# Folded query projection moved into the first scoring pass, with the GpSimd setup reordered around it

A Trainium2 kernel in raw Bass, reviewed for correctness before it was run.

## The reference

~~~python
import numpy as np
import jax
import jax.numpy as jnp
def _softmax(x, axis=-1):
    return jax.nn.softmax(x, axis=axis)
def _gelu(x):
    return jax.nn.gelu(x, approximate=True)
def _silu(x):
    return jax.nn.silu(x)
def _sigmoid(x):
    return jax.nn.sigmoid(x)
def _layernorm(x, axis=-1, eps=1e-05):
    m = jnp.mean(x, axis=axis, keepdims=True)
    v = jnp.var(x, axis=axis, keepdims=True)
    return (x - m) / jnp.sqrt(v + eps)
def _scatter_add(tgt, idx, src, axis=0):
    return tgt.at[idx].add(src)
def _segment_sum(src, seg, n):
    return jax.ops.segment_sum(src, seg, n)
kernel_name = 'mk_flamingo_gated_d1_seqx_r8_ae7838'
def setup_inputs(seed: int=0):
    np.random.seed(seed)
    _w = jnp.asarray
    def _rec_inputs():
        import jax
        import jax.numpy as jnp
        _rk = jax.random.key(seed)
        x = 7.22e-05 + 1 * jax.random.normal(jax.random.fold_in(_rk, 1), (1, 1024, 128), jnp.float32)
        _lenS = 1024 - jax.random.randint(jax.random.fold_in(_rk, 7), (1,), 0, max(1, 1024 // 4) + 1, jnp.int32)
        _lenS2 = 6404 - jax.random.randint(jax.random.fold_in(_rk, 8), (1,), 0, max(1, 6404 // 4) + 1, jnp.int32)
        _ctx_1024P = jax.random.normal(jax.random.fold_in(_rk, 11), (1, 16, 128), jnp.float32)
        _ctx_1024c = jax.random.dirichlet(jax.random.fold_in(_rk, 511), 0.3 * jnp.ones((16,), jnp.float32), (1, 6404))
        _ctx_1024t = jnp.einsum('bsk,bkd->bsd', _ctx_1024c, _ctx_1024P)
        _ctx_1024t = _ctx_1024t * jax.lax.rsqrt(jnp.mean(jnp.square(_ctx_1024t)) + 1e-12) * 0.953939
        ctx_1024 = 4.13588e-05 + 0.999923 * (_ctx_1024t + 0.3 * jax.random.normal(jax.random.fold_in(_rk, 611), (1, 6404, 128), jnp.float32))
        _g = jax.random.normal(jax.random.fold_in(_rk, 9001), (2, 1), jnp.float32)
        _g = jnp.sign(_g) * jnp.maximum(jnp.abs(_g), 1.0) + (_g == 0) * 1.0
        g_xattn = _g[0]
        g_ffn = _g[1]
        return (x, ctx_1024, g_xattn, g_ffn)
    x, ctx_1024, g_xattn, g_ffn = _rec_inputs()
    def _L0_xattn_setup():
        import jax, jax.numpy as jnp
        import numpy as np
        N_HEAD = 16
        key = jax.random.key(seed)
        ks = jax.random.split(key, 5)
        b, l, d = (4, 256, 128)
        dh = d // N_HEAD
        return {'q': jax.random.normal(ks[0], (b, l, d), dtype=jnp.float32), 'kv': jax.random.normal(ks[1], (b, l, d), dtype=jnp.float32), 'Wq': jax.random.normal(ks[2], (d, d), dtype=jnp.float32) * 0.02, 'Wkv': jax.random.normal(ks[3], (2 * dh, d), dtype=jnp.float32) * 0.02, 'Wc': jax.random.normal(ks[4], (d, d), dtype=jnp.float32) * 0.02}
    _L0_xattn_all = _L0_xattn_setup()
    _L0_xattn_in = {k: v for k, v in _L0_xattn_all.items() if k in ('Wq', 'Wkv', 'Wc')}
    del _L0_xattn_all
    def _L0_ffn_setup():
        import jax, jax.numpy as jnp
        import numpy as np
        N_EMBD = 128
        N_EXPERTS = 8
        TOP_K = 2
        CAPACITY_FACTOR = 1.25
        key = jax.random.key(seed)
        ks = jax.random.split(key, 8)
        B, T, C, E, H = (8, 256, N_EMBD, N_EXPERTS, 4 * N_EMBD)
        w = lambda k, shape: jax.random.normal(k, shape, jnp.float32) * 0.02
        return {'x': jax.random.normal(ks[0], (B, T, C), jnp.float32), 'rW1': w(ks[1], (C, H)), 'rb1': jnp.zeros((H,), jnp.float32), 'rW2': w(ks[2], (H, H)), 'rb2': jnp.zeros((H,), jnp.float32), 'rW3': w(ks[3], (H, E)), 'rb3': jnp.zeros((E,), jnp.float32), 'eW1': w(ks[4], (E, C, H)), 'eb1': jnp.zeros((E, H), jnp.float32), 'eW2': w(ks[5], (E, H, C)), 'eb2': jnp.zeros((E, C), jnp.float32)}
    _L0_ffn_all = _L0_ffn_setup()
    _L0_ffn_in = {k: v for k, v in _L0_ffn_all.items() if k in ('rW1', 'rb1', 'rW2', 'rb2', 'rW3', 'rb3', 'eW1', 'eb1', 'eW2', 'eb2')}
    del _L0_ffn_all
    return {'x': x, 'ctx_1024': ctx_1024, 'g_xattn': g_xattn, 'g_ffn': g_ffn, 'L0_xattn_Wq': _L0_xattn_in['Wq'], 'L0_xattn_Wkv': _L0_xattn_in['Wkv'], 'L0_xattn_Wc': _L0_xattn_in['Wc'], 'L0_ffn_rW1': _L0_ffn_in['rW1'], 'L0_ffn_rb1': _L0_ffn_in['rb1'], 'L0_ffn_rW2': _L0_ffn_in['rW2'], 'L0_ffn_rb2': _L0_ffn_in['rb2'], 'L0_ffn_rW3': _L0_ffn_in['rW3'], 'L0_ffn_rb3': _L0_ffn_in['rb3'], 'L0_ffn_eW1': _L0_ffn_in['eW1'], 'L0_ffn_eb1': _L0_ffn_in['eb1'], 'L0_ffn_eW2': _L0_ffn_in['eW2'], 'L0_ffn_eb2': _L0_ffn_in['eb2']}
def reference(x, ctx_1024, g_xattn, g_ffn, L0_xattn_Wq, L0_xattn_Wkv, L0_xattn_Wc, L0_ffn_rW1, L0_ffn_rb1, L0_ffn_rW2, L0_ffn_rb2, L0_ffn_rW3, L0_ffn_rb3, L0_ffn_eW1, L0_ffn_eb1, L0_ffn_eW2, L0_ffn_eb2):
    import jax
    import jax.numpy as jnp
    def _L0_xattn_ref(q, kv, Wq, Wkv, Wc):
        import jax, jax.numpy as jnp
        import numpy as np
        N_HEAD = 16
        b, l, d = q.shape
        h = N_HEAD
        dh = d // h
        qp = jnp.einsum('bld,ed->ble', q, Wq)
        scores = jnp.einsum('bld,bmd->blm', qp, kv)
        idx = jnp.argmax(scores, axis=-1)
        mem = jnp.take_along_axis(kv, idx[..., None], axis=1)
        mkv = jnp.einsum('bld,ed->ble', mem, Wkv)
        mk, mv = jnp.split(mkv, 2, axis=-1)
        qh = qp.reshape(b, l, h, dh).transpose(0, 2, 1, 3)
        scale = 1.0 / np.sqrt(dh).astype(np.float32)
        logits = jnp.einsum('bhld,bmd->bhlm', qh, mk) * scale
        attn = jax.nn.softmax(logits, axis=-1)
        out = jnp.einsum('bhlm,bmd->bhld', attn, mv)
        out = out.transpose(0, 2, 1, 3).reshape(b, l, d)
        return jnp.einsum('bld,ed->ble', out, Wc)
    def _L0_ffn_ref(x, rW1, rb1, rW2, rb2, rW3, rb3, eW1, eb1, eW2, eb2):
        import jax, jax.numpy as jnp
        import numpy as np
        N_EMBD = 128
        N_EXPERTS = 8
        TOP_K = 2
        CAPACITY_FACTOR = 1.25
        B, T, C = x.shape
        E = rb3.shape[0]
        k = TOP_K
        capacity = int(T / E * CAPACITY_FACTOR)
        h = jax.nn.relu(x @ rW1 + rb1)
        h = jax.nn.relu(h @ rW2 + rb2)
        scales = jax.nn.softmax(h @ rW3 + rb3, axis=-1)
        topk_scales, topk_experts = jax.lax.top_k(scales, k)
        e_flat = topk_experts.reshape(B, T * k)
        onehot = jax.nn.one_hot(e_flat, E, dtype=jnp.int32)
        pos_excl = jnp.cumsum(onehot, axis=1) - onehot
        pos = jnp.take_along_axis(pos_excl, e_flat[..., None], axis=-1)[..., 0]
        keep = pos < capacity
        pos_c = jnp.where(keep, pos, capacity)
        b_idx = jnp.broadcast_to(jnp.arange(B)[:, None], (B, T * k))
        x_rep = jnp.repeat(x, k, axis=1)
        dispatched = jnp.zeros((E, B, capacity, C), x.dtype)
        dispatched = dispatched.at[e_flat, b_idx, pos_c].set(jnp.where(keep[..., None], x_rep, 0.0), mode='drop')
        hh = jax.nn.relu(jnp.einsum('ebnc,ech->ebnh', dispatched, eW1) + eb1[:, None, None, :])
        eout = jnp.einsum('ebnh,ehc->ebnc', hh, eW2) + eb2[:, None, None, :]
        gathered = eout[e_flat, b_idx, pos_c]
        gathered = jnp.where(keep[..., None], gathered, 0.0).reshape(B, T, k, C)
        out = jnp.sum(topk_scales[..., None] * gathered, axis=2)
        return out
    x = x + jnp.tanh(g_xattn[0]) * _L0_xattn_ref(_layernorm(x, axis=-1), ctx_1024, L0_xattn_Wq, L0_xattn_Wkv, L0_xattn_Wc)
    x = x + jnp.tanh(g_ffn[0]) * _L0_ffn_ref(_layernorm(x, axis=-1), L0_ffn_rW1, L0_ffn_rb1, L0_ffn_rW2, L0_ffn_rb2, L0_ffn_rW3, L0_ffn_rb3, L0_ffn_eW1, L0_ffn_eb1, L0_ffn_eW2, L0_ffn_eb2)
    return x
_drawn_inputs = setup_inputs
def setup_inputs(seed=0):
    import zlib
    import numpy as np
    out = dict(_drawn_inputs(seed))
    spreads = {'L0_ffn_rb1': (0.0, 0.8),
     'L0_ffn_rb2': (0.0, 0.744),
     'L0_ffn_rb3': (0.0, 0.539),
     'L0_ffn_eb1': (0.0, 0.8),
     'L0_ffn_eb2': (0.0, 0.8)}
    factors = {'ctx_1024': 2.842,
     'L0_xattn_Wq': 8.0,
     'L0_xattn_Wkv': 3.074,
     'L0_ffn_rW1': 7.707,
     'L0_ffn_rW2': 8.0,
     'L0_ffn_rW3': 6.71,
     'L0_ffn_eW1': 8.0,
     'L0_ffn_eW2': 7.899}
    for name, (base, spread) in spreads.items():
        noise = np.random.default_rng([zlib.crc32(name.encode()), seed]).standard_normal(out[name].shape)
        drawn = base * np.exp(spread * noise) if base else spread * noise
        out[name] = jnp.asarray(drawn.astype(out[name].dtype))
    for name, factor in factors.items():
        out[name] = (out[name] * factor).astype(out[name].dtype)
    return out
~~~

## The kernel before

This version passed the check below.

Parts that the change does not touch are left out, as marked.

~~~python
from contextlib import ExitStack
import concourse.bass as bass
from concourse import mybir
F32 = mybir.dt.float32
F32R = mybir.dt.float32r
U32 = mybir.dt.uint32
ALU = mybir.AluOpType
ACT = mybir.ActivationFunctionType
AX = mybir.AxisListType
P = 128
D = 128
TOK = 1024
NT = TOK // P
M = 6404
PAIRS = M // 2
NKV = -(-PAIRS // P)
TAIL = PAIRS - (NKV - 1) * P
H, DH = 16, 8
HALF = 512
NL = TOK // HALF
SCALE = 1.0 / (DH ** 0.5)
EPS = 1e-5
HID = 4 * D
KH = HID // P
E, TOPK = 8, 2
CAP = int(TOK / E * 1.25)
SLOTS = E * CAP
NS = SLOTS // P
NG, GH = 4, 4
RS = 32
W = 256
NQ = TOK // W
TQ = W // P
HB = HALF // W
NCH = 8
CH_ENDS = [2 * -(-PAIRS * (c + 1) // (2 * NCH)) for c in range(NCH)]
CHUNKS = [(0 if c == 0 else CH_ENDS[c - 1], CH_ENDS[c]) for c in range(NCH)]
CHUNK = max(e - b for b, e in CHUNKS)
MID = CHUNKS[NCH // 2][0]
NKG = -(-PAIRS // HALF)
LOWEST = -3.0e38
LEAD = 5
FAR = 16384.0
def program(nc, x, ctx_mem, g_xattn, g_ffn, Wq, Wkv, Wc, rW1, rb1, rW2, rb2, rW3, rb3, eW1, eb1, eW2, eb2, out):
# ... lines 45 to 48 left out
    with ExitStack() as stack:
        def sb(name, shape, dt=F32):
            return stack.enter_context(nc.sbuf_tensor(name, shape, dt))
        def sem(name):
            return stack.enter_context(nc.semaphore(name))
        ps = stack.enter_context(nc.psum_tensor("ps", [P, 8 * HALF], F32))
# ... lines 55 to 61 left out
        C_WQ, C_WC, C_WKV, C_B, C_ROW = 0, 128, 256, 272, 320
# ... lines 63 to 82 left out
        def sba(name, shape, dt=F32):
            return attention.enter_context(nc.sbuf_tensor(name, shape, dt))
# ... lines 85 to 97 left out
        with ExitStack() as early:
            gain = early.enter_context(nc.sbuf_tensor("gain", [P, 3, CHUNK], F32))
            q_nat = early.enter_context(nc.sbuf_tensor("q_nat", [P, NT, D], F32))
            q_a = early.enter_context(nc.sbuf_tensor("q_a", [P, HALF], F32R))
            q_x = early.enter_context(nc.sbuf_tensor("q_x", [P, HALF], F32))
# ... lines 103 to 169 left out
        with ExitStack() as hidden:
            h1 = hidden.enter_context(nc.sbuf_tensor("h1", [P, KH, TOK], F32))
            h2 = hidden.enter_context(nc.sbuf_tensor("h2", [P, KH, TOK], F32))
# ... lines 173 to 240 left out
        KV_PIECE = 5
# ... lines 242 to 273 left out
        HIDDEN_AT = {0: [(1, 0), (1, 1)], 1: [(1, 2)], 2: [(1, 3)], 3: [(2, 0)], 6: [(2, 1)], 7: [(2, 2)]}
# ... lines 275 to 287 left out
        def _(sp):
            sp.dma_start(x_sb[:], xf.rearrange("(t p) d -> p t d", p=P)).then_inc(s_x, 16)
            for j in range(5):
                rows = kv_pairs[j * KV_PIECE * P:(j + 1) * KV_PIECE * P, :]
                sp.dma_start(kv_nat[:, j * KV_PIECE:(j + 1) * KV_PIECE].rearrange("p t two d -> p t (two d)"),
                             rows.rearrange("(t p) d -> p t d", p=P)).then_inc(s_kv[j], 16)
            sp.dma_start(kv_nat[0:TAIL, NKV - 1].rearrange("p two d -> p (two d)"),
                         kv_pairs[(NKV - 1) * P:PAIRS, :]).then_inc(s_kv[5], 16)
            sp.dma_start(rw1_sb[:], rW1).then_inc(s_w, 16)
            sp.dma_start(rw2_sb[:], rW2.rearrange("(k p) n -> p k n", p=P)).then_inc(s_w, 16)
# ... lines 298 to 314 left out
        def _(pool):
            n = [0]
            def link(ins):
                n[0] += 1
                ins.then_inc(s_pool, 1)
                pool.wait_ge(s_pool, n[0])
            link(pool.memset(ident[:], 0.0))
            pool.affine_select(out=ident[:], in_=ident[:], compare_op=ALU.not_equal, fill=1.0, base=0,
                               pattern=[[-1, P]], channel_multiplier=1).then_inc(s_const, 1)
            link(pool.memset(ones[:], 1.0))
            pool.affine_select(out=below[:], in_=ones[:], compare_op=ALU.is_gt, fill=0.0, base=0,
                               pattern=[[1, P]], channel_multiplier=-1).then_inc(s_const, 1)
            link(pool.memset(minus_half[:], -0.5))
            for j in range(6):
                pool.wait_ge(s_kv[j], 16)
                r, tiles = (P, slice(j * KV_PIECE, (j + 1) * KV_PIECE)) if j < 5 else (TAIL, slice(NKV - 1, NKV))
                pool.tensor_tensor(kv_nat[0:r, tiles, 1, :], kv_nat[0:r, tiles, 1, :], kv_nat[0:r, tiles, 0, :],
                                   ALU.subtract).then_inc(s_kd, 1)
                if j == 0:
                    pool.wait_ge(s_ve, 1)
                    pool.tensor_tensor(rstd[:], var_eps[:], minus_half[:], ALU.pow).then_inc(s_rstd, 1)
            link(pool.iota(iota8_i[:], pattern=[[1, E]], base=0, channel_multiplier=0))
            pool.tensor_copy(iota8[:], iota8_i[:]).then_inc(s_const, 1)
            link(pool.memset(not_earlier[:], 0.0))
            link(pool.affine_select(out=not_earlier[:], in_=not_earlier[:], compare_op=ALU.is_gt, fill=-FAR,
                                    base=0, pattern=[[-1, P]], channel_multiplier=1))
            link(pool.iota(iota_i[:], pattern=[[1, P]], base=1, channel_multiplier=0))
            link(pool.tensor_copy(iota1[:], iota_i[:]))
            link(pool.tensor_scalar(thr[:], iota1[:, 0:NS], float(P), -float(P), ALU.mult, ALU.add))
            link(pool.iota(part_i[:], pattern=[[0, 1]], base=0, channel_multiplier=1))
            link(pool.tensor_copy(rr[:], part_i[:]))
            for j in range(1, GH):
                link(pool.tensor_scalar(ge[:, j:j + 1], rr[:], float(RS), -float(RS), ALU.is_ge, ALU.mult))
                link(pool.tensor_tensor(rr[:], rr[:], ge[:, j:j + 1], ALU.add))
            for k, r in enumerate((DH, 2 * DH, 3 * DH, 3 * DH + 2)):
                link(pool.tensor_scalar(ge[:, 4 + k:5 + k], rr[:], float(r), None, ALU.is_ge))
            link(pool.tensor_tensor(q_low[:], ge[:, 4:5], ge[:, 5:6], ALU.subtract))
            link(pool.tensor_tensor(k_low[:], ge[:, 5:6], ge[:, 6:7], ALU.subtract))
            link(pool.tensor_tensor(k_one[:], ge[:, 6:7], ge[:, 7:8], ALU.subtract))
            link(pool.tensor_scalar(q_sgn[:], q_low[:], -2.0, 1.0, ALU.mult, ALU.add))
            link(pool.tensor_scalar(k_sgn[:], k_low[:], -2.0, 1.0, ALU.mult, ALU.add))
            link(pool.memset(wq_rep[:], 0.0))
            pool.memset(wk_rep[:], 0.0).then_inc(s_const, 1)
            link(pool.memset(first[:], 0.0))
            link(pool.memset(seen_f[:], 0.0))
            link(pool.memset(hits_a[:], 0.0))
            pool.memset(v_ext[:], 0.0)
            pool.memset(kd_blk[:].bitcast(F32), 0.0)
            def low_queries(k):
                g, half = k // NL, k % NL
                pool.wait_ge(s_qa, k + 1)
                pool.tensor_tensor(q_rows[:, g, half * HALF:(half + 1) * HALF], q_x[:], q_a[:].bitcast(F32), ALU.add
                                   ).then_inc(s_q4u, 1)
            def index_of(i):
                link(pool.tensor_copy(at_f[:], at[:, i % 2:i % 2 + 1]))
                pool.wait_ge(s_dot, i + 1)
                link(pool.tensor_scalar(odd[:], dot[:, i % 2:i % 2 + 1], 0.0, None, ALU.is_gt))
                link(pool.tensor_scalar(idxf[:, i:i + 1], at_f[:], 2.0, odd[:, 0:1], ALU.mult, ALU.add))
                if i:
                    pool.wait_ge(s_row, i)
                pool.tensor_scalar(diag[:], ident[:], idxf[:, i:i + 1], None, ALU.mult).then_inc(s_diag, 1)
            def own_row(i):
                pool.wait_ge(s_rowc, i + 1)
                if i:
                    pool.wait_ge(s_hits, i)
                pool.tensor_tensor(own[:], id_row[:, i * P:(i + 1) * P], not_earlier[:], ALU.add).then_inc(s_own, 1)
            def first_of(i):
                pool.wait_ge(s_hits, i + 1)
                link(pool.tensor_tensor(hits_a[:, i:i + 1], hits_a[:, i:i + 1], hits_b[:, i:i + 1], ALU.add))
                link(pool.tensor_scalar(first[:, i:i + 1], hits_a[:, i:i + 1], 0.0, None, ALU.is_equal))
                pool.tensor_tensor(seen_f[:, i + 1:i + 2], seen_f[:, i:i + 1], first[:, i:i + 1], ALU.add
                                   ).then_inc(s_first, 1)
                pool.wait_ge(s_first, i + 1)
            for i in range(NT):
                if i >= 1:
                    low_queries(i - 1)
                if i >= 2:
                    own_row(i - 2)
                if i >= 1:
                    index_of(i - 1)
                if i >= 2:
                    first_of(i - 2)
                if i == NT - 1:
                    own_row(i - 1)
                b2 = i % 2
                pool.wait_ge(s_at, i + 1)
                pool.indirect_dma_start(out=pair[:, b2, :], out_offset=None, in_=kv_pairs,
                                        in_offset=bass.IndirectOffsetOnAxis(ap=at[:, b2:b2 + 1], axis=0)
                                        ).then_inc(s_pair[b2], 16)
                pool.wait_ge(s_pair[b2], 16 * (i // 2 + 1))
                link(pool.tensor_tensor(pair[:, b2, D:], pair[:, b2, D:], pair[:, b2, 0:D], ALU.subtract))
                pool.wait_ge(s_qn, NL)
                pool.tensor_tensor(pair[:, b2, 0:D], pair[:, b2, D:], q_nat[:, i, :], ALU.mult).then_inc(s_dots, 1)
            index_of(NT - 1)
            first_of(NT - 2)
            own_row(NT - 1)
            first_of(NT - 1)
            low_queries(NT - 1)
            pool.wait_ge(s_dots, NT)
            pool.wait_ge(s_q4u, NT)
            pool.wait_ge(s_scu, NT * NCH)
            pool.memset(k_blk[:].bitcast(F32), 0.0).then_inc(s_kz, 1)
            def gather(T):
                pool.wait_ge(s_idxc, 1)
                for t in range(T):
                    if t >= 4:
                        pool.wait_ge(s_mT, t - 3)
                    pool.indirect_dma_start(out=mem[:, t, :], out_offset=None, in_=kv,
                                            in_offset=bass.IndirectOffsetOnAxis(ap=row_u[:, t:t + 1], axis=0)
                                            ).then_inc(s_mem[t % 4], 16)
            by_count(pool, gather)
            for half in range(NL):
                pool.wait_ge(s_ve, half + 2)
                t = slice(4 * half, 4 * half + 4)
                pool.tensor_tensor(rstd[:, t], var_eps[:, t], minus_half[:, t], ALU.pow).then_inc(s_rstd, 1)
            pool.wait_ge(s_x1, NT)
            link(pool.iota(tok1_i8[:], pattern=[[P, NT]], base=1, channel_multiplier=1))
# ... lines 432 to 434 left out
            pool.sem_inc(s_tok, 1)
            pool.wait_ge(s_xh, NL)
            pool.tensor_tensor(xn_lo[:], xn[:], xn_hi[:], ALU.subtract).then_inc(s_xl, 1)
            link(pool.iota(tok1_i[:], pattern=[[1, TOK]], base=1, channel_multiplier=0))
            pool.tensor_copy(tok1_row[:], tok1_i[:]).then_inc(s_tok, 1)
        @block.scalar
        def _(act):
            act.dma_start(wq_nat[:], Wq).then_inc(s_wql, 16)
            act.dma_start(wkv_nat[:], Wkv).then_inc(s_small, 16)
            act.dma_start(wc_nat[:], Wc).then_inc(s_small, 16)
            act.dma_start(bias_nat[0:E * KH, :], eb1.rearrange("e (k p) -> (e k) p", p=P)).then_inc(s_small, 16)
            act.dma_start(bias_nat[E * KH:E * KH + KH, :], rb1.rearrange("(k p) -> k p", p=P)).then_inc(s_small, 16)
            act.dma_start(bias_nat[E * KH + KH:E * KH + 2 * KH, :], rb2.rearrange("(k p) -> k p", p=P)).then_inc(s_small, 16)
            act.dma_start(row10[0:1, 0:E], rb3.rearrange("(a e) -> a e", a=1)).then_inc(s_small, 16)
            act.dma_start(row10[0:1, E:E + 1], g_xattn.rearrange("(a e) -> a e", a=1)).then_inc(s_small, 16)
            act.dma_start(row10[0:1, E + 1:E + 2], g_ffn.rearrange("(a e) -> a e", a=1)).then_inc(s_small, 16)
            act.dma_start(bias_nat[E * KH + 2 * KH:, :], eb2).then_inc(s_small, 16)
            act.wait_ge(s_cT, 1)
            act.copy(consts[:, 0:D], ps[:, 3 * HALF:3 * HALF + D]).then_inc(s_cs, 1)
            def round_kv(jobs):
                for k in jobs:
                    g, part = divmod(k, 2)
                    act.wait_ge(s_kvT, k + 1)
                    cols = slice(g * HALF, min((g + 1) * HALF, PAIRS))
                    act.copy(kvt_hi[part][:, cols], ps[:, (6 + part) * HALF:(6 + part) * HALF + cols.stop - cols.start]
                             ).then_inc(s_khi, 1)
            round_kv(turns(-1))
            for n in range(NL):
                act.wait_ge(s_xT, n + 1)
                act.copy(xnT[:, n * HALF:(n + 1) * HALF], bank(4 + n)).then_inc(s_xTs, 1)
            for n in range(NL):
                act.wait_ge(s_qp, n + 1)
                act.copy(q_hi[:, n * HALF:(n + 1) * HALF], bank(4 + n)).then_inc(s_qhi, 1)
            round_kv(turns(0))
            for n in range(NL):
                act.wait_ge(s_qnp, n + 1)
                act.copy(q_nat[:, 4 * n:4 * n + 4, :], bank(4 + n).rearrange("p (t e) -> p t e", t=4)).then_inc(s_qn, 1)
            def index_row(i):
                act.wait_ge(s_row, i + 1)
                act.copy(id_row[:, i * P:(i + 1) * P], ps[:, 6 * HALF:6 * HALF + P]).then_inc(s_rowc, 1)
            def side_jobs(i):
                if i >= 2:
                    index_row(i - 2)
                act.wait_ge(s_q4, i)
                if i >= 2:
                    act.wait_ge(s_q4u, i - 1)
                act.activation(q_x[:], bank(7), ACT.Identity, scale=q_low[:, 0:1])
                act.activation(q_a[:], bank(7), ACT.Identity, scale=q_sgn[:, 0:1]).then_inc(s_qa, 1)
            for i in range(NT):
                for c, (start, end) in enumerate(CHUNKS):
                    if i == 0 and c:
                        round_kv(turns(c))
                    m = i * NCH + c
                    act.wait_ge(s_scd, m + 1)
                    if m >= 3:
                        act.wait_ge(s_scu, m - 2)
                    b = (2 * (m % 3) + 1) * HALF
                    act.activation(gain[:, m % 3, 0:end - start], ps[:, b:b + end - start], ACT.Relu).then_inc(s_rl, 1)
                    if c == 2 and i >= 1:
                        side_jobs(i)
                if i == 0:
                    act.wait_ge(s_cT, 2)
                    act.copy(consts[:, D:C_ROW + 10], ps[:, 7 * HALF + D:7 * HALF + C_ROW + 10]).then_inc(s_cs, 1)
                    act.wait_ge(s_cs, 2)
                    act.activation(gates[:], consts[:, C_ROW + E:C_ROW + E + 2], ACT.Tanh).then_inc(s_cs, 1)
                    act.wait_ge(s_const, 4)
                    act.copy(wk_rep[:, :, 0:3 * DH].rearrange("p j (r d) -> p j r d", r=3),
                             consts[:, C_WKV:C_WKV + DH].unsqueeze(1).unsqueeze(1).broadcast_to([P, GH, 3, DH])
                             ).then_inc(s_cs, 1)
                    act.copy(wq_rep[:, :, 0:3 * DH].rearrange("p h (r d) -> p h r d", r=3),
                             consts[:, C_WQ:C_WQ + D].rearrange("p (h d) -> p h d", h=H).unsqueeze(2)
                             .broadcast_to([P, H, 3, DH])).then_inc(s_cs, 1)
            side_jobs(NT)
            index_row(NT - 1)
            def hidden_rows(layer, half, k):
                src, done, to, c = ((s_h1, s_h1s, h1, C_B + E * KH) if layer == 1 else
                                    (s_h2, s_h2s, h2, C_B + E * KH + KH))
                n = KH * half + k
                act.wait_ge(src, n + 1)
                act.activation(to[:, k, half * HALF:(half + 1) * HALF], bank(n % 4), ACT.Relu,
                               bias=consts[:, c + k:c + k + 1]).then_inc(done, 1)
            def attention_act(T):
                for t in range(T + 1):
                    if t < T:
                        act.wait_ge(s_mT, t + 1)
                        act.copy(memT[:, t * P:(t + 1) * P], ps[:, (t % 2) * HALF:(t % 2) * HALF + P]).then_inc(s_mTs, 1)
                    if t:
                        act.wait_ge(s_mkv, t)
# ... lines 523 to 525 left out
                        act.activation(k_a[:, (t - 1) % 2, :], ps[:, b * HALF:b * HALF + P], ACT.Identity,
                                       scale=k_sgn[:, 0:1], bias=k_one[:, 0:1]).then_inc(s_ka, 1)
                act.wait_ge(s_kdp, 1)
                act.activation(kd_a[:, 0:T * P // 2], ps[:, 0:T * P // 2], ACT.Identity, scale=k_sgn[:, 0:1]
# ... lines 530 to 539 left out
                def copy_av(group):
                    q, g = divmod(group, NG)
                    act.wait_ge(s_avd, (group + 1) * T)
                    if q >= 2:
                        act.wait_ge(s_avT, TQ * (q - 1))
                    act.copy(av[:, q % 2, g, :], ps[:, 6 * HALF:6 * HALF + W]).then_inc(s_avc, 1)
                for period in range(1, NQ + 2):
                    for s in range(steps):
# ... lines 548 to 550 left out
                        if period >= 2 and s >= 3 and (s - 3) % 4 == 0 and (s - 3) // 4 < TQ:
                            act.wait_ge(s_attT, TQ * (period - 2) + (s - 3) // 4 + 1)
                            act.copy(attT[:], ps[:, 7 * HALF:7 * HALF + P]).then_inc(s_attTs, 1)
                        take = jobs_at(T, (period - 1) * steps + s) if period <= NQ else ()
                        for m in take[:1]:
                            rise_of(m)
                        if period <= NQ:
# ... lines 558 to 560 left out
                            for b in range(GH // HB):
                                act.wait_ge(s_lg, n + 1)
                                act.activation(probs[:, u % 2, b * HB:(b + 1) * HB, :], bank(4 + n % 2), ACT.Exp,
                                               scale=SCALE).then_inc(s_ex, 1)
                                n += 1
                        for m in take[1:]:
# ... lines 567 to 570 left out
                        if period == NQ + 1 and s == 0:
                            act.wait_ge(s_xT, NL + 1)
                            act.copy(xnT[:, 0:HALF], bank(4)).then_inc(s_xTs, 1)
                        if period == NQ + 1 and s == 3:
                            for layer, k in HIDDEN_AT[s - 1]:
                                hidden_rows(layer, 0, k)
            by_count(act, attention_act)
            act.wait_ge(s_x1, NT)
            act.copy(xn_hi[:, 0:4, :], xn[:, 0:4, :]).then_inc(s_xh, 1)
            hidden_rows(2, 0, 3)
            act.wait_ge(s_xT, NL + 2)
            act.copy(xnT[:, HALF:], bank(5)).then_inc(s_xTs, 1)
            for k in range(KH):
                hidden_rows(1, 1, k)
            act.copy(xn_hi[:, 4:, :], xn[:, 4:, :]).then_inc(s_xh, 1)
            for k in range(KH):
                hidden_rows(2, 1, k)
            act.wait_ge(s_m8, 1)
            act.activation(e8[:], below_top[:], ACT.Exp).then_inc(s_e8, 1)
            for b in range(3):
                w = min(HALF, SLOTS - b * HALF)
                act.wait_ge(s_tr, b + 1)
                act.copy(tok_of[:, b * HALF:b * HALF + w], ps[:, b * HALF:b * HALF + w]).then_inc(s_trc, 1)
            for b in range(3):
                w = min(HALF, SLOTS - b * HALF)
                act.wait_ge(s_putu, (b + 1) * NT)
                act.copy(dT[:, b * HALF:b * HALF + w], ps[:, b * HALF:b * HALF + w]).then_inc(s_dTs, 1)
            for e in range(E + 2):
                for k in (range(KH) if e < E else ()):
# ... lines 600 to 603 left out
                    act.activation(hh[:, e % 2, k, :], ps[:, b * HALF:b * HALF + CAP], ACT.Relu,
                                   bias=consts[:, C_B + KH * e + k:C_B + KH * e + k + 1]).then_inc(s_e1s, 1)
                if e >= 2 and e - 2 in groups:
                    act.wait_ge(s_eT, groups.index(e - 2) + 1)
                    for n, t in enumerate(done_with[e - 2]):
                        act.activation(eo[:, t, 0, :], ps[:, 6 * HALF + n * P:6 * HALF + (n + 1) * P], ACT.Identity,
                                       scale=info[:, 1, t:t + 1]).then_inc(s_eh, 1)
        @block.vector
        def _(dve):
            n = [0]
            def link(ins):
                n[0] += 1
                ins.then_inc(s_dve, 1)
                dve.wait_ge(s_dve, n[0])
            def normalise(src, tiles, phase):
                dve.wait_ge(s_rstd, phase)
                for i in tiles:
                    dve.tensor_scalar(xn[:, i, :], src[:, i, :], mv[:, i, 0:1], rstd[:, i:i + 1],
                                      ALU.subtract, ALU.mult).then_inc(s_xn, 1)
            link(dve.memset(best[:], LOWEST))
            dve.wait_ge(s_x, 16)
            dve.wait_ge(s_const, 1)
            for i in range(NT):
                n[0] += 1
# ... lines 628 to 632 left out
            dve.wait_ge(s_dve, n[0])
            dve.tensor_scalar(var_eps[:], mv[:, :, 1], EPS, None, ALU.add).then_inc(s_ve, 1)
            normalise(x_sb, range(NT), 1)
            def kvt_lows(jobs):
                for k in jobs:
# ... lines 638 to 640 left out
                    dve.tensor_tensor(kvt_lo[part][:, cols], ps[:, (6 + part) * HALF:(6 + part) * HALF + cols.stop - cols.start],
                                      kvt_hi[part][:, cols], ALU.subtract).then_inc(s_klo, 1)
            kvt_lows(turns(-1))
            for h in range(NL):
                dve.wait_ge(s_qhi, h + 1)
                dve.tensor_tensor(q_lo[:, h * HALF:(h + 1) * HALF], bank(4 + h), q_hi[:, h * HALF:(h + 1) * HALF],
                                  ALU.subtract).then_inc(s_qlo, 1)
            def dot_of(i):
                dve.wait_ge(s_dots, i + 1)
# ... lines 650 to 661 left out
            for i in range(NT):
                b2 = i % 2
                for c, (start, end) in enumerate(CHUNKS):
# ... lines 665 to 682 left out
                    if c == NCH - 1:
                        n[0] += 1
                        dve.tensor_tensor(later[:], best8[:, b2, 1, 0:1], best8[:, b2, 0, 0:1], ALU.is_gt).then_inc(s_dve, 1)
                        dve.wait_ge(s_idx, 2 * i + 2)
                        link(dve.scalar_tensor_tensor(out=apart[:], in0=at8[:, b2, 1, 0:1], scalar=float(MID),
# ... lines 688 to 722 left out
            def attention_dve(T):
# ... lines 724 to 761 left out
                def max_job(m):
# ... lines 763 to 782 left out
                    else:
# ... lines 784 to 786 left out
                        dve.scalar_tensor_tensor(out=nm_lo[:, c], in0=mt, scalar=-1.0, in1=nm_hi[:, c].bitcast(F32),
                                                 op0=ALU.mult, op1=ALU.subtract).then_inc(s_p1u, 1)
                for m in jobs_at(T, -1):
                    max_job(m)
                for period in range(1, NQ + 2):
                    for s in range(steps):
                        if period >= 2 and s >= 2 and s % 2 == 0 and (s - 2) // 4 < TQ:
# ... lines 794 to 801 left out
                            else:
# ... lines 803 to 809 left out
                                if i % 4 == 3:
                                    t = slice(i - 3, i + 1)
                                    dve.tensor_scalar(var_eps[:, t], mv[:, t, 1], EPS, None, ALU.add).then_inc(s_ve, 1)
                        if period == NQ and s == 1:
                            normalise(x1, range(4), 2)
# ... lines 815 to 824 left out
            dve.wait_ge(s_dve, n[0])
            dve.tensor_tensor(below_top[:], m8[:], m8[:, :, 0:1].broadcast_to([P, NT, 8]), ALU.subtract).then_inc(s_m8, 1)
            for i in range(NT):
                n[0] += 1
# ... lines 829 to 854 left out
            n[0] += 1
            dve.tensor_scalar(keep[:], place[:], float(CAP), None, ALU.is_lt).then_inc(s_dve, 1)
            link(dve.scalar_tensor_tensor(out=dest[:], in0=i8f[:].rearrange("p k t -> p (k t)"), scalar=float(CAP),
                                          in1=place[:], op0=ALU.mult, op1=ALU.add))
# ... lines 859 to 867 left out
            dve.tensor_tensor(pick_a[:, :, 2, :], iota1[:, 0:NS].unsqueeze(1).broadcast_to([P, kt, NS]),
                              slot_a[:].unsqueeze(2).broadcast_to([P, kt, NS]), ALU.is_equal).then_inc(s_dve, 1)
            link(dve.scalar_tensor_tensor(out=slot_b[:], in0=slot_a[:], scalar=-float(P), in1=slot1[:],
                                          op0=ALU.mult, op1=ALU.add))
            link(dve.tensor_scalar(slot_b[:], slot_b[:], float(P), None, ALU.add))
            for k in range(TOPK):
                n[0] += 1
                dve.tensor_tensor(pick_a[:, k * NT:(k + 1) * NT, 0, :], pick_a[:, k * NT:(k + 1) * NT, 2, :],
                                  tok1[:].unsqueeze(2).broadcast_to([P, NT, NS]), ALU.mult).then_inc(s_dve, 1)
            link(dve.tensor_tensor(pick_a[:, :, 1, :], pick_a[:, :, 2, :],
                                   weight[:].unsqueeze(2).broadcast_to([P, kt, NS]), ALU.mult))
            for i in range(kt):
                dve.tensor_scalar(pick_b[:, i, :], iota1[:], slot_b[:, i:i + 1], None, ALU.is_equal).then_inc(s_pb, 1)
            dve.wait_ge(s_in, 1)
            link(dve.tensor_copy(info[:].rearrange("p k s -> p (k s)"), ps[:, 5 * HALF:5 * HALF + 2 * NS]))
# ... lines 883 to 894 left out
            for e in range(E + 2):
# ... lines 896 to 902 left out
                if e >= 2 and e - 2 in groups:
                    rows_done += len(done_with[e - 2])
                    dve.wait_ge(s_eh, rows_done)
                    for k, t in enumerate(done_with[e - 2]):
                        dve.scalar_tensor_tensor(out=eo[:, t, 1, :], in0=ps[:, 6 * HALF + k * P:6 * HALF + (k + 1) * P],
                                                 scalar=info[:, 1, t:t + 1], in1=eo[:, t, 0, :].bitcast(F32),
                                                 op0=ALU.mult, op1=ALU.subtract).then_inc(s_eo, 1)
            for i in range(NT):
                dve.wait_ge(s_cmb, i // 2 + 1)
                c = combine_at(i)
                link(dve.tensor_tensor(acc[:, i, :], ps[:, c:c + D], x1[:, i, :], ALU.add))
                dve.tensor_tensor(fin[:, i, :], ps[:, c + D:c + 2 * D], acc[:, i, :], ALU.add).then_inc(s_fin, 1)
        @block.tensor
        def _(pe):
            b5, b7 = 5 * HALF, 7 * HALF
            pe.wait_ge(s_const, 1)
            pe.wait_ge(s_wql, 16)
            pe.transpose(ps[:, 3 * HALF + C_WQ:3 * HALF + C_WQ + D], wq_nat[:], ident[:]).then_inc(s_cT, 1)
            def turn_kv(jobs):
                for k in jobs:
                    g, part = divmod(k, 2)
                    if k >= 2:
                        pe.wait_ge(s_klo, k - 1)
                    for t in range(4 * g, min(4 * g + 4, NKV)):
                        pe.wait_ge(s_kd, t // KV_PIECE + 1)
                        r = P if t < NKV - 1 else TAIL
                        col = (6 + part) * HALF + (t - 4 * g) * P
                        last = pe.transpose(ps[:, col:col + r], kv_nat[0:r, t, part, :], ident[0:r, 0:r])
                    last.then_inc(s_kvT, 1)
            turn_kv(turns(-1))
            for half in range(NL):
                pe.wait_ge(s_xn, 4 * (half + 1))
                for t in range(4):
                    last = pe.transpose(ps[:, (4 + half) * HALF + t * P:(4 + half) * HALF + (t + 1) * P],
                                        xn[:, 4 * half + t, :], ident[:])
                last.then_inc(s_xT, 1)
            pe.wait_ge(s_cs, 1)
            for half in range(NL):
                pe.wait_ge(s_xTs, half + 1)
                pe.matmul(bank(4 + half), consts[:, C_WQ:C_WQ + D], xnT[:, half * HALF:(half + 1) * HALF],
                          start=True, stop=True).then_inc(s_qp, 1)
            turn_kv(turns(0))
            for half in range(NL):
# ... lines 946 to 951 left out
            def small_operands():
                pe.wait_ge(s_const, 2)
                pe.wait_ge(s_small, 16 * 9)
                pe.wait_ge(s_klo, 2 * NKG)
                pe.transpose(ps[:, b7 + C_WC:b7 + C_WC + D], wc_nat[:], ident[:])
                pe.transpose(ps[:, b7 + C_WKV:b7 + C_WKV + 2 * DH], wkv_nat[:], ident[0:2 * DH, 0:2 * DH])
                nb = E * KH + 2 * KH + E
                pe.transpose(ps[:, b7 + C_B:b7 + C_B + nb], bias_nat[:], ident[0:nb, 0:nb])
                pe.matmul(ps[:, b7 + C_ROW:b7 + C_ROW + 10], ones[0:1, :], row10[:], start=True, stop=True
                          ).then_inc(s_cT, 1)
            def index_row(i):
                pe.wait_ge(s_diag, i + 1)
                if i:
                    pe.wait_ge(s_rowc, i)
                pe.matmul(ps[:, 6 * HALF:6 * HALF + P], ones[:], diag[:], start=True, stop=True).then_inc(s_row, 1)
            def side_jobs(i):
                if i >= 2:
                    index_row(i - 2)
                g, half = (i - 1) // NL, (i - 1) % NL
                pe.wait_ge(s_cs, 5)
                if i >= 2:
                    pe.wait_ge(s_qa, i - 1)
                pe.matmul(bank(7), wq_rep[:, GH * g:GH * (g + 1), :].rearrange("p j r -> p (j r)"),
                          xnT[:, half * HALF:(half + 1) * HALF], start=True, stop=True).then_inc(s_q4, 1)
            for i in range(NT):
                q_h, q_l = q_hi[:, i * P:(i + 1) * P], q_lo[:, i * P:(i + 1) * P]
                for c, (start, end) in enumerate(CHUNKS):
                    if i == 0:
                        if c:
                            turn_kv(turns(c))
                        pe.wait_ge(s_klo, turns(c).start)
                    m = i * NCH + c
                    if m == 0:
                        pe.wait_ge(s_qn, NL)
                    if m >= 3:
                        pe.wait_ge(s_scu, m - 2)
                    for part, done in ((1, s_scd), (0, s_sc)):
# ... lines 989 to 992 left out
                        pe.matmul(o, q_h, lo, start=False, stop=False)
                        pe.matmul(o, q_l, hi, start=False, stop=True).then_inc(done, 1)
                    if c == 2 and i >= 1:
                        side_jobs(i)
# ... lines 997 to 1003 left out
            pe.matmul(sl, below[:], first[:], start=True, stop=False)
            pe.matmul(sl, ones[:], seen_f[:], start=False, stop=True).then_inc(s_slot, 1)
            pe.wait_ge(s_scu, NT * NCH)
            for i in range(NT):
# ... lines 1008 to 1031 left out
            def attention_pe(T):
                for t in range(T + 1):
# ... lines 1034 to 1038 left out
                    if t:
# ... lines 1040 to 1048 left out
                        pe.matmul(ps[:, bv:bv + DH], memT[:, k * P:(k + 1) * P], consts[:, C_WKV + DH:C_WKV + 2 * DH],
                                  start=True, stop=True).then_inc(s_mkv, 1)
                hk = T * P // 2
                pe.wait_ge(s_md, 1)
# ... lines 1053 to 1055 left out
                pe.wait_ge(s_kdb, 1)
                pe.wait_ge(s_q4u, NT)
                jobs, steps, n = max_jobs(T), NG * T, 0
                hu = 2 if T <= 4 else 1
                def weigh(u):
                    group, t = divmod(u, T)
                    pe.wait_ge(s_ex, (GH // HB) * (u + 1))
                    if t == 0 and group:
                        pe.wait_ge(s_avc, group)
# ... lines 1065 to 1069 left out
                def max_job(m):
# ... lines 1071 to 1077 left out
                    if unit is None:
                        pe.wait_ge(s_p1u, m if m == len(jobs) - 1 else m - 1)
                        pe.transpose(ps[0:H, 2 * place_of(T, m) * HALF:2 * place_of(T, m) * HALF + P], mx[:, i, :], ident[:]
                                     ).then_inc(s_p1, 1)
# ... lines 1082 to 1098 left out
                for period in range(1, NQ + 2):
                    for s in range(steps):
# ... lines 1101 to 1124 left out
                        if period == NQ + 1 and s == 0:
# ... lines 1126 to 1128 left out
                            pe.wait_ge(s_nmrow[NQ - 1], 32)
                            pe.wait_ge(s_xTs, NL + 1)
                        if period >= 2 and s >= 1 and (s - 1) // 4 < TQ:
                            i = TQ * (period - 2) + (s - 1) // 4
# ... lines 1133 to 1231 left out
_INS = ['x', 'ctx_1024', 'g_xattn', 'g_ffn', 'L0_xattn_Wq', 'L0_xattn_Wkv', 'L0_xattn_Wc', 'L0_ffn_rW1', 'L0_ffn_rb1',
        'L0_ffn_rW2', 'L0_ffn_rb2', 'L0_ffn_rW3', 'L0_ffn_rb3', 'L0_ffn_eW1', 'L0_ffn_eb1', 'L0_ffn_eW2', 'L0_ffn_eb2']
def kernel(**inputs):
# ... lines 1235 to 1240 left out
    for name in _INS:
        a = _np.ascontiguousarray(inputs[name])
        arrays[f"in_{name}_dram"] = a
        args.append(nc.dram_tensor(f"in_{name}_dram", a.shape, _mybir.dt.from_np(a.dtype), kind="ExternalInput").ap())
    args.append(nc.dram_tensor("out_0_dram", (1, TOK, D), _mybir.dt.float32, kind="ExternalOutput").ap())
# ... lines 1246 to 1249 left out
~~~

## The change

The replicated, folded query rows were built one block per query tile, in the side jobs of tiles 1 to 8. The change builds six of the eight blocks by the end of the first tile, in PSUM bank 6 right after each key group from the second on is transposed, and leaves two blocks for tiles 1 and 2 in bank 7. GpSimd therefore prepares the row masks and the zeroed `wq_rep` before the key differences. ScalarE fills `wq_rep` after its `q_hi` copies, before `round_kv(turns(0))`, and the `s_const` and `s_cs` counts shift to match.

~~~diff
--- before.py
+++ after.py
@@ -324,24 +324,8 @@
             link(pool.memset(ones[:], 1.0))
             pool.affine_select(out=below[:], in_=ones[:], compare_op=ALU.is_gt, fill=0.0, base=0,
                                pattern=[[1, P]], channel_multiplier=-1).then_inc(s_const, 1)
             link(pool.memset(minus_half[:], -0.5))
-            for j in range(6):
-                pool.wait_ge(s_kv[j], 16)
-                r, tiles = (P, slice(j * KV_PIECE, (j + 1) * KV_PIECE)) if j < 5 else (TAIL, slice(NKV - 1, NKV))
-                pool.tensor_tensor(kv_nat[0:r, tiles, 1, :], kv_nat[0:r, tiles, 1, :], kv_nat[0:r, tiles, 0, :],
-                                   ALU.subtract).then_inc(s_kd, 1)
-                if j == 0:
-                    pool.wait_ge(s_ve, 1)
-                    pool.tensor_tensor(rstd[:], var_eps[:], minus_half[:], ALU.pow).then_inc(s_rstd, 1)
-            link(pool.iota(iota8_i[:], pattern=[[1, E]], base=0, channel_multiplier=0))
-            pool.tensor_copy(iota8[:], iota8_i[:]).then_inc(s_const, 1)
-            link(pool.memset(not_earlier[:], 0.0))
-            link(pool.affine_select(out=not_earlier[:], in_=not_earlier[:], compare_op=ALU.is_gt, fill=-FAR,
-                                    base=0, pattern=[[-1, P]], channel_multiplier=1))
-            link(pool.iota(iota_i[:], pattern=[[1, P]], base=1, channel_multiplier=0))
-            link(pool.tensor_copy(iota1[:], iota_i[:]))
-            link(pool.tensor_scalar(thr[:], iota1[:, 0:NS], float(P), -float(P), ALU.mult, ALU.add))
             link(pool.iota(part_i[:], pattern=[[0, 1]], base=0, channel_multiplier=1))
             link(pool.tensor_copy(rr[:], part_i[:]))
             for j in range(1, GH):
                 link(pool.tensor_scalar(ge[:, j:j + 1], rr[:], float(RS), -float(RS), ALU.is_ge, ALU.mult))
@@ -352,20 +336,38 @@
             link(pool.tensor_tensor(k_low[:], ge[:, 5:6], ge[:, 6:7], ALU.subtract))
             link(pool.tensor_tensor(k_one[:], ge[:, 6:7], ge[:, 7:8], ALU.subtract))
             link(pool.tensor_scalar(q_sgn[:], q_low[:], -2.0, 1.0, ALU.mult, ALU.add))
             link(pool.tensor_scalar(k_sgn[:], k_low[:], -2.0, 1.0, ALU.mult, ALU.add))
-            link(pool.memset(wq_rep[:], 0.0))
+            pool.memset(wq_rep[:], 0.0).then_inc(s_const, 1)
+            for j in range(6):
+                pool.wait_ge(s_kv[j], 16)
+                r, tiles = (P, slice(j * KV_PIECE, (j + 1) * KV_PIECE)) if j < 5 else (TAIL, slice(NKV - 1, NKV))
+                pool.tensor_tensor(kv_nat[0:r, tiles, 1, :], kv_nat[0:r, tiles, 1, :], kv_nat[0:r, tiles, 0, :],
+                                   ALU.subtract).then_inc(s_kd, 1)
+                if j == 0:
+                    pool.wait_ge(s_ve, 1)
+                    pool.tensor_tensor(rstd[:], var_eps[:], minus_half[:], ALU.pow).then_inc(s_rstd, 1)
+            def low_queries(k):
+                g, half = k // NL, k % NL
+                pool.wait_ge(s_qa, k + 1)
+                pool.tensor_tensor(q_rows[:, g, half * HALF:(half + 1) * HALF], q_x[:], q_a[:].bitcast(F32), ALU.add
+                                   ).then_inc(s_q4u, 1)
+            for k in range(NKG - 1):
+                low_queries(k)
+            link(pool.iota(iota8_i[:], pattern=[[1, E]], base=0, channel_multiplier=0))
+            pool.tensor_copy(iota8[:], iota8_i[:]).then_inc(s_const, 1)
+            link(pool.memset(not_earlier[:], 0.0))
+            link(pool.affine_select(out=not_earlier[:], in_=not_earlier[:], compare_op=ALU.is_gt, fill=-FAR,
+                                    base=0, pattern=[[-1, P]], channel_multiplier=1))
+            link(pool.iota(iota_i[:], pattern=[[1, P]], base=1, channel_multiplier=0))
+            link(pool.tensor_copy(iota1[:], iota_i[:]))
+            link(pool.tensor_scalar(thr[:], iota1[:, 0:NS], float(P), -float(P), ALU.mult, ALU.add))
             pool.memset(wk_rep[:], 0.0).then_inc(s_const, 1)
             link(pool.memset(first[:], 0.0))
             link(pool.memset(seen_f[:], 0.0))
             link(pool.memset(hits_a[:], 0.0))
             pool.memset(v_ext[:], 0.0)
             pool.memset(kd_blk[:].bitcast(F32), 0.0)
-            def low_queries(k):
-                g, half = k // NL, k % NL
-                pool.wait_ge(s_qa, k + 1)
-                pool.tensor_tensor(q_rows[:, g, half * HALF:(half + 1) * HALF], q_x[:], q_a[:].bitcast(F32), ALU.add
-                                   ).then_inc(s_q4u, 1)
             def index_of(i):
                 link(pool.tensor_copy(at_f[:], at[:, i % 2:i % 2 + 1]))
                 pool.wait_ge(s_dot, i + 1)
                 link(pool.tensor_scalar(odd[:], dot[:, i % 2:i % 2 + 1], 0.0, None, ALU.is_gt))
@@ -385,10 +387,10 @@
                 pool.tensor_tensor(seen_f[:, i + 1:i + 2], seen_f[:, i:i + 1], first[:, i:i + 1], ALU.add
                                    ).then_inc(s_first, 1)
                 pool.wait_ge(s_first, i + 1)
             for i in range(NT):
-                if i >= 1:
-                    low_queries(i - 1)
+                if 1 <= i <= NT - NKG + 1:
+                    low_queries(i + NKG - 2)
                 if i >= 2:
                     own_row(i - 2)
                 if i >= 1:
                     index_of(i - 1)
@@ -408,9 +410,8 @@
             index_of(NT - 1)
             first_of(NT - 2)
             own_row(NT - 1)
             first_of(NT - 1)
-            low_queries(NT - 1)
             pool.wait_ge(s_dots, NT)
             pool.wait_ge(s_q4u, NT)
             pool.wait_ge(s_scu, NT * NCH)
             pool.memset(k_blk[:].bitcast(F32), 0.0).then_inc(s_kz, 1)
@@ -450,22 +451,34 @@
             act.dma_start(row10[0:1, E + 1:E + 2], g_ffn.rearrange("(a e) -> a e", a=1)).then_inc(s_small, 16)
             act.dma_start(bias_nat[E * KH + 2 * KH:, :], eb2).then_inc(s_small, 16)
             act.wait_ge(s_cT, 1)
             act.copy(consts[:, 0:D], ps[:, 3 * HALF:3 * HALF + D]).then_inc(s_cs, 1)
+            def round_queries(k, b):
+                act.wait_ge(s_q4, k + 1)
+                if k:
+                    act.wait_ge(s_q4u, k)
+                act.activation(q_x[:], bank(b), ACT.Identity, scale=q_low[:, 0:1])
+                act.activation(q_a[:], bank(b), ACT.Identity, scale=q_sgn[:, 0:1]).then_inc(s_qa, 1)
             def round_kv(jobs):
                 for k in jobs:
                     g, part = divmod(k, 2)
                     act.wait_ge(s_kvT, k + 1)
                     cols = slice(g * HALF, min((g + 1) * HALF, PAIRS))
                     act.copy(kvt_hi[part][:, cols], ps[:, (6 + part) * HALF:(6 + part) * HALF + cols.stop - cols.start]
                              ).then_inc(s_khi, 1)
+                    if part and g:
+                        round_queries(g - 1, 6)
             round_kv(turns(-1))
             for n in range(NL):
                 act.wait_ge(s_xT, n + 1)
                 act.copy(xnT[:, n * HALF:(n + 1) * HALF], bank(4 + n)).then_inc(s_xTs, 1)
             for n in range(NL):
                 act.wait_ge(s_qp, n + 1)
                 act.copy(q_hi[:, n * HALF:(n + 1) * HALF], bank(4 + n)).then_inc(s_qhi, 1)
+            act.wait_ge(s_const, 3)
+            act.copy(wq_rep[:, :, 0:3 * DH].rearrange("p h (r d) -> p h r d", r=3),
+                     consts[:, C_WQ:C_WQ + D].rearrange("p (h d) -> p h d", h=H).unsqueeze(2)
+                     .broadcast_to([P, H, 3, DH])).then_inc(s_cs, 1)
             round_kv(turns(0))
             for n in range(NL):
                 act.wait_ge(s_qnp, n + 1)
                 act.copy(q_nat[:, 4 * n:4 * n + 4, :], bank(4 + n).rearrange("p (t e) -> p t e", t=4)).then_inc(s_qn, 1)
@@ -474,13 +487,10 @@
                 act.copy(id_row[:, i * P:(i + 1) * P], ps[:, 6 * HALF:6 * HALF + P]).then_inc(s_rowc, 1)
             def side_jobs(i):
                 if i >= 2:
                     index_row(i - 2)
-                act.wait_ge(s_q4, i)
-                if i >= 2:
-                    act.wait_ge(s_q4u, i - 1)
-                act.activation(q_x[:], bank(7), ACT.Identity, scale=q_low[:, 0:1])
-                act.activation(q_a[:], bank(7), ACT.Identity, scale=q_sgn[:, 0:1]).then_inc(s_qa, 1)
+                if i + NKG - 2 < NT:
+                    round_queries(i + NKG - 2, 7)
             for i in range(NT):
                 for c, (start, end) in enumerate(CHUNKS):
                     if i == 0 and c:
                         round_kv(turns(c))
@@ -494,17 +504,14 @@
                         side_jobs(i)
                 if i == 0:
                     act.wait_ge(s_cT, 2)
                     act.copy(consts[:, D:C_ROW + 10], ps[:, 7 * HALF + D:7 * HALF + C_ROW + 10]).then_inc(s_cs, 1)
-                    act.wait_ge(s_cs, 2)
+                    act.wait_ge(s_cs, 3)
                     act.activation(gates[:], consts[:, C_ROW + E:C_ROW + E + 2], ACT.Tanh).then_inc(s_cs, 1)
-                    act.wait_ge(s_const, 4)
+                    act.wait_ge(s_const, 5)
                     act.copy(wk_rep[:, :, 0:3 * DH].rearrange("p j (r d) -> p j r d", r=3),
                              consts[:, C_WKV:C_WKV + DH].unsqueeze(1).unsqueeze(1).broadcast_to([P, GH, 3, DH])
                              ).then_inc(s_cs, 1)
-                    act.copy(wq_rep[:, :, 0:3 * DH].rearrange("p h (r d) -> p h r d", r=3),
-                             consts[:, C_WQ:C_WQ + D].rearrange("p (h d) -> p h d", h=H).unsqueeze(2)
-                             .broadcast_to([P, H, 3, DH])).then_inc(s_cs, 1)
             side_jobs(NT)
             index_row(NT - 1)
             def hidden_rows(layer, half, k):
                 src, done, to, c = ((s_h1, s_h1s, h1, C_B + E * KH) if layer == 1 else
@@ -917,19 +924,32 @@
             b5, b7 = 5 * HALF, 7 * HALF
             pe.wait_ge(s_const, 1)
             pe.wait_ge(s_wql, 16)
             pe.transpose(ps[:, 3 * HALF + C_WQ:3 * HALF + C_WQ + D], wq_nat[:], ident[:]).then_inc(s_cT, 1)
+            def queries(k, b):
+                g, half = k // NL, k % NL
+                if k:
+                    pe.wait_ge(s_qa, k)
+                else:
+                    pe.wait_ge(s_cs, 2)
+                pe.matmul(bank(b), wq_rep[:, GH * g:GH * (g + 1), :].rearrange("p j r -> p (j r)"),
+                          xnT[:, half * HALF:(half + 1) * HALF], start=True, stop=True).then_inc(s_q4, 1)
             def turn_kv(jobs):
                 for k in jobs:
                     g, part = divmod(k, 2)
                     if k >= 2:
                         pe.wait_ge(s_klo, k - 1)
+                    if k >= 4 and part == 0:
+                        pe.wait_ge(s_qa, g - 1)
                     for t in range(4 * g, min(4 * g + 4, NKV)):
                         pe.wait_ge(s_kd, t // KV_PIECE + 1)
                         r = P if t < NKV - 1 else TAIL
                         col = (6 + part) * HALF + (t - 4 * g) * P
                         last = pe.transpose(ps[:, col:col + r], kv_nat[0:r, t, part, :], ident[0:r, 0:r])
                     last.then_inc(s_kvT, 1)
+                    if part and g:
+                        pe.wait_ge(s_klo, k)
+                        queries(g - 1, 6)
             turn_kv(turns(-1))
             for half in range(NL):
                 pe.wait_ge(s_xn, 4 * (half + 1))
                 for t in range(4):
@@ -966,14 +986,11 @@
                 pe.matmul(ps[:, 6 * HALF:6 * HALF + P], ones[:], diag[:], start=True, stop=True).then_inc(s_row, 1)
             def side_jobs(i):
                 if i >= 2:
                     index_row(i - 2)
-                g, half = (i - 1) // NL, (i - 1) % NL
-                pe.wait_ge(s_cs, 5)
-                if i >= 2:
-                    pe.wait_ge(s_qa, i - 1)
-                pe.matmul(bank(7), wq_rep[:, GH * g:GH * (g + 1), :].rearrange("p j r -> p (j r)"),
-                          xnT[:, half * HALF:(half + 1) * HALF], start=True, stop=True).then_inc(s_q4, 1)
+                if i + NKG - 2 < NT:
+                    pe.wait_ge(s_cs, 5)
+                    queries(i + NKG - 2, 7)
             for i in range(NT):
                 q_h, q_l = q_hi[:, i * P:(i + 1) * P], q_lo[:, i * P:(i + 1) * P]
                 for c, (start, end) in enumerate(CHUNKS):
                     if i == 0:
~~~

## The check

The check is the build for the chip, then a run in the instruction-level simulator with its race detector on. The run must end, and the outputs must be finite and agree with the reference within bounds. The ways it can end:

A. it passes
B. a data race: two accesses to the same memory (SBUF, PSUM or DRAM) that nothing orders, a PSUM bank conflict among them
C. a semaphore race: a wait that different increments can meet, or an increment or clear that is not ordered with a wait and can change what the wait sees
D. deadlock or hang: instructions wait on each other for ever, whether the build finds the cycle, the simulator stops, or the run times out
E. NaN or inf turns up in an output or on the way
F. wrong values: finite, but they differ from the reference by more than the check allows
G. a read of memory that was never written or still holds another tile's data, or an access out of bounds
H. the build refuses the kernel: no space, an operand or instruction that the hardware rules do not allow, or a check of the builder such as low-precision accumulation
I. the chip stops the program with an error

## The review, before the run

**Sizes.** PAIRS = 3202, NKV = 26, NKG = 7, NT = 8, NL = 2. There are 14 key-transpose jobs: even ones in bank 6, odd ones in bank 7.

**Block counts.**
- In `turn_kv`, `if part and g` fires for g = 1..6, giving blocks 0..5. `round_kv` on ScalarE uses the same condition.
- GpSimd runs `for k in range(NKG - 1)`, also 0..5.
- In the side jobs, `i + NKG - 2 < NT` admits i = 1, 2, giving blocks 6 and 7. GpSimd's `1 <= i <= NT - NKG + 1` is i = 1, 2 as well.
- `s_q4`, `s_qa` and `s_q4u` each reach 8, so the `s_q4u, NT` waits are met. The g/half mapping is unchanged.

**Bank 6.**
- Job 2g is read by ScalarE and then VectorE. `pe.wait_ge(s_klo, k)` with k = 2g+1 means jobs 0..2g are evacuated before `queries(g-1, 6)` writes.
- The next even job waits `s_qa, g-1`, which covers the block left by the previous group.
- `index_row(0)` reuses bank 6 at i = 2. By then the tensor engine has waited `s_qa` ≥ 6 inside `queries(6, 7)`.

**Bank 7.**
- `small_operands` waits for all 14 lows.
- `queries(6, 7)` waits `s_cs, 5`, which follows the copy out of bank 7. `queries(7, 7)` waits `s_qa` ≥ 7.

**`q_x`, `q_a`.** These are single buffers. ScalarE waits `s_q4u, k` before block k and GpSimd waits `s_qa, k + 1`, so both directions are ordered.

**`s_const`.** The order is now ident 1, below 2, `wq_rep` 3, `iota8` 4, `wk_rep` 5. ScalarE waits 3 and 5 correctly. `q_low` and `q_sgn` are linked before increment 3, so the first `round_queries` sees them. A VectorE wait of 3 for `iota8` in the omitted lines would now be weak. The routing use comes after `s_rstd` phase 2, a later GpSimd instruction, so ordering would still hold.

**`s_cs`.** The order is now Wq 1, `wq_rep` 2, other constants 3, gates 4, `wk_rep` 5. `queries(0)` waits 2 and the tanh waits 3.

**ScalarE read after its own write.** The early `wq_rep` copy reads `consts[:, C_WQ:C_WQ + D]` with no direct `s_cs` wait. It is ordered through the tensor engine: `pe.wait_ge(s_cs, 1)` precedes the `s_qp` matmuls, and ScalarE waits both `s_qp` counts first.

**GpSimd memsets now after six low queries.** `v_ext`, `kd_blk` and `hits_a` are zeroed after `s_q4u` = 6. ScalarE later waits `s_q4u` ≥ 7 and the tensor engine waits 8, both after the memsets. VectorE is ordered by `s_dots` and `s_own`.

**Progress.**
- GpSimd stalls on `s_qa` up to 6 before `iota8` and the index work. Its key differences and `wq_rep` come first and need only DMA and `s_ve`. Nothing visible in tile 0 needs the delayed work until ScalarE's `s_const, 5`, after all chunks.
- `round_queries(g-1)` waits for block g-2 on GpSimd, which is already free to run.
- The tensor engine now waits for a low of the current turn before issuing that chunk's scores. VectorE must therefore run `kvt_lows(turns(c))` before it waits for chunk c. Those lines are omitted; ScalarE's order (`round_kv(turns(c))` first) suggests VectorE does the same.
- `turns(-1)` must hold group 0 only, or `queries(0)` would wait on an `s_cs` that ScalarE has not reached. Chunk 0 ends at pair 402, below 512, so one group suffices.

**SBUF.** `q_rows` is written earlier than before. If it shared bytes with `kv_nat`, later transposes would race. No wait in the old code hints at such sharing, whereas `k_blk` carries explicit waits for its reuse.

**Numerics and operands.** The same matmul, the same two activations and the same add are used. `xnT` is complete before `queries(0)` because both `s_xTs` waits precede it.

**Least trusted place.** The new `pe.wait_ge(s_klo, k)` inside `turn_kv`, set against VectorE's unseen order of lows and chunk work.

Chances: A 76%, B 7%, C 2%, D 9%, E 1%, F 2%, G 1%, H 1%, I 1%.

Forecast: A.

## The result

The version passed the check.

## Which parts matter

Each of these was run through the same check:

- the change without its part at lines 468 to 500 (from `round_kv(turns(0))`) of the kernel before: deadlocked ("DeadlockException: Deadlock detected! / simulate(): machine quiescent with 56 timeline(s) still parked — deadlock: /   core 0 I-183: parked on SemWait { wait: SyncWait { sync_type: semaphore, id: 142, ant_name: Some("q_rows_rounded"), wait_mode: sem_ge_imm, wait_value: Some(1), wait_reg: None }, receive_overhead_ns: 35 }")
- the change without its part at lines 926 to 975 (from `for t in range(4 * g, min(4 * g + 4, NKV)):`) of the kernel before: deadlocked ("DeadlockException: Deadlock detected! / simulate(): machine quiescent with 33 timeline(s) still parked — deadlock: /   core 0 I-183: parked on SemWait { wait: SyncWait { sync_type: semaphore, id: 142, ant_name: Some("q_rows_rounded"), wait_mode: sem_ge_imm, wait_value: Some(1), wait_reg: None }, receive_overhead_ns: 35 }")

## Why

The version holds because six query blocks moved to matching places in all three engine streams, and the counters that carry them moved with them. The passing run confirms the whole. The two runs with a part left out decide only two places.

**Producer and consumer of each block.** The tensor engine's `if part and g:` and ScalarE's `if part and g:` both fire after jobs 3, 5, 7, 9, 11 and 13, that is g = 1 to 6. GpSimd's `for k in range(NKG - 1)` makes six matching adds. Blocks 6 and 7 follow in the side jobs of tiles 1 and 2. All three counts reach 8.

The run without lines 926 to 975 breaks this pairing. ScalarE then waits `s_q4` ≥ 1 in `round_queries(0, 6)` after job 3, while the tensor engine issues its first query matmul only in the side jobs of tile 1. Job 6 needs `s_klo` ≥ 5, so it needs the rounded copy of job 4. That copy comes after the stuck wait in ScalarE's stream, so the tensor engine cannot reach tile 1. The run deadlocked.

**The early copy into `wq_rep`.** `queries(0, 6)` waits `s_cs` ≥ 2, and the second increment is the copy placed before `round_kv(turns(0))`. Leaving out lines 468 to 500 drops that copy. The next `s_cs` increment on ScalarE then comes after the chunk loop of tile 0, behind the `s_q4` ≥ 1 wait of `round_queries(0, 6)`. The tensor engine waits for ScalarE, which waits for the tensor engine. That run deadlocked too.

Both messages print a wait for "q_rows_rounded" to reach 1. This fits GpSimd's `pool.wait_ge(s_qa, k + 1)` at k = 0, which would be a victim downstream of either cycle. The line that gives the semaphore its name is not printed, so the match is an inference.

**Position of job 3.** Had `turns(-1)` contained job 3, the tensor engine would have waited on `s_cs` ≥ 2 before issuing the `s_qp` matmuls that ScalarE needs before the early copy. The pass rules this out.

**Bank 6.** `pe.wait_ge(s_klo, k)` with k = 2g + 1 counts lows 0 to 2g, so VectorE has finished with bank 6, and its subtraction needs ScalarE's copy first. A wait of k - 1 would leave job 2g's read unordered with the query matmul (not run). The next even job waits `s_qa, g - 1` for its own g, so the previous block has been read. Without it, transposes could overwrite a block that ScalarE still reads (not run). `index_row(0)` comes at i = 2, after `queries(6, 7)` waited `s_qa` ≥ 6.

**Single buffers `q_x` and `q_a`.** ScalarE's `act.wait_ge(s_q4u, k)` and GpSimd's `pool.wait_ge(s_qa, k + 1)` order both directions. GpSimd had to move as well: its old first `low_queries` sat in trip i = 1, after trip 0's `s_at` wait, while ScalarE needs `s_q4u` ≥ 1 for block 1 before its tile 0 can end (not run).

**Renumbered counts.** `s_const` 3 now means `wq_rep` is zeroed, and the masks were linked before it. The waits `s_cs, 3` and `s_const, 5` follow the new order. That left-out lines using these counters remain right rests on the pass alone.

The evidence does not show whether the move saves time, nor which single wait is needed for race freedom.

## On a chip

The gain in time is open, because nothing shown measures it. By the Trainium skill's SBUF page, a VectorE instruction with two SBUF inputs, or one in a 2-port mode, and a GpSimd instruction reading SBUF can block each other, so the six moved GpSimd adds may cost or delay something in the first tile.

## The review in hindsight

The forecast was right. The decisive steps were the block counts ("`s_q4`, `s_qa` and `s_q4u` each reach 8"), the order of `s_cs` increments, and the bank 6 arithmetic with k = 2g+1.

The review also named a condition on which progress hangs: "`turns(-1)` must hold group 0 only, or `queries(0)` would wait on an `s_cs` that ScalarE has not reached". The pass shows that job 3, the first that issues a query matmul, is not in `turns(-1)`, and the run without the early copy shows how tightly that `s_cs` count is tied to ScalarE's position.

Its least trusted place was the new `s_klo` wait against VectorE's order of lows and chunk work. That order is in left-out lines, and the pass closes it.

One small weakness is the remark "VectorE is ordered by `s_dots` and `s_own`", which names no line for the VectorE wait on `s_own`.

## What to carry to other kernels

When work moves earlier across several engines, place its matmul, its evacuation and its consumer in each engine's code order, and check that no increment an early wait needs stands, in its own engine's stream, behind a wait that depends on that early wait. Both partial versions here deadlocked because one engine's half of the move was left out. Renumber each shared counter by listing its increments in the new order. The wait that a deadlock message prints can be a victim: both runs printed the same wait although different parts were missing.
